# A change to a kernel

A Trainium2 kernel in raw Bass. Each change is traced through the code before it is run; then its result is given, and at the end why.

## The inputs

From the reference program:

~~~python
kernel_name = 'mk_flamingo_gated_d2_seqx_r8_975eb1'
~~~

The reference program's inputs, by name, type and shape:

~~~text
x: float32 [8, 128, 128]
ctx_1024: float32 [8, 128, 128]
g_xattn: float32 [2]
g_ffn: float32 [2]
L0_xattn_w_q: float32 [128, 128]
L0_xattn_b_q: float32 [128]
L0_xattn_w_k: float32 [128, 128]
L0_xattn_b_k: float32 [128]
L0_xattn_w_v: float32 [128, 128]
L0_xattn_b_v: float32 [128]
L0_xattn_w_o: float32 [128, 128]
L0_xattn_b_o: float32 [128]
L0_ffn_w_gate: float32 [512, 128]
L0_ffn_w_up: float32 [512, 128]
L0_ffn_w_down: float32 [128, 512]
L1_xattn_Wq: float32 [128, 128]
L1_xattn_bq: float32 [128]
L1_xattn_Wk: float32 [128, 128]
L1_xattn_bk: float32 [128]
L1_xattn_Wv: float32 [128, 128]
L1_xattn_bv: float32 [128]
L1_xattn_Wo: float32 [128, 128]
L1_xattn_bo: float32 [128]
L1_ffn_Wg: float32 [16, 128]
L1_ffn_We_gate: float32 [16, 64, 128]
L1_ffn_We_up: float32 [16, 64, 128]
L1_ffn_We_down: float32 [16, 128, 64]
L1_ffn_Ws_gate: float32 [256, 128]
L1_ffn_Ws_up: float32 [256, 128]
L1_ffn_Ws_down: float32 [128, 256]
L1_ffn_Wsg: float32 [1, 128]
~~~

## The kernel

This version passes the check below. Parts that the changes do not touch are left out, as marked.

~~~python
from contextlib import ExitStack
import numpy as np
import concourse.bass as bass
from concourse import mybir
F32 = mybir.dt.float32
BF16 = mybir.dt.bfloat16
ALU = mybir.AluOpType
ACT = mybir.ActivationFunctionType
AX = mybir.AxisListType
B, S, D = 8, 128, 128
H, DK = 16, 8
NG, NJ = 8, 2
Q_PART = (0, 0, 1, 0, 2, 1, 1, 2)
K_PART = (0, 1, 0, 2, 0, 1, 2, 1)
NB = 4
VH = 8 * 128
DIAG = 128 + DK
INNER = 512
KEYS = 8
HALF = 4
NE, HID, SHARED = 16, 64, 256
NR = NE + 1
NC = (NE * HID + SHARED) // 128
SCALE = float(DK) ** -0.5
EPS = 1e-5
QMIN = 1e-5
MAGIC = 1.5 * 2.0 ** 23
MASKED = -1e30
A_WQ, A_WK, A_WV, A_WO, A_ID, A_BO, A_BV = (128 * k for k in range(7))
A_BQ, A_BK, A_GX, A_GF = 896, 897, 898, 900
A_COLS = 902
L_WQ, L_WK, L_WV, L_WO, L_SEES, L_BO, L_BQ = (128 * k for k in range(7))
L_BK, L_BV = 896, 897
L_COLS = 898
def build(nc, x, ctxT, aw, fw, lw, sel, ew, out):
    es = ExitStack()
    with es:
        def sb(name, shape, dt=F32):
            return es.enter_context(nc.sbuf_tensor(name, shape, dt))
        def sem(name):
            return es.enter_context(nc.semaphore(name))
        bank = [es.enter_context(nc.psum_tensor(f"bank{i}", [128, 512], F32)) for i in range(8)]
# ... lines 43 to 61 left out
        W = HALF * 128
        xn = sb("xn", [128, 2, W])
        xnT = sb("xnT", [128, 2, W])
        full = sb("full", [128, 4, W])
        rest1 = sb("rest1", [128, 4, W])
        parts = sb("parts", [128, 4, 3, W], BF16)
        qx = sb("qx", [128, NG, B * S], BF16)
        kx = sb("kx", [128, NG, NJ, B * S], BF16)
        mx = sb("mx", [128, NB, 4])
        sx = sb("sx", [128, NB, W])
        pr = sb("pr", [128, NB, W])
# ... lines 73 to 83 left out
        fdown = sb("fdown", [128, 1])
        fq32 = sb("fq32", [128, 3 * INNER])
        fq = sb("fq", [128, 3, INNER], BF16)
        kxf = kx[:, :, :, :].rearrange("p g j t -> p (g j t)").bitcast(F32)
        f_xn = kxf[:, 0:B * D]
        f_t = kxf[:, B * D:2 * B * D]
        f_xq = sb("f_xq", [128, B * D], BF16)
# ... lines 91 to 126 left out
        e_h = rest1[:, 0:2, :]
        names = """ld_x ld_c0 ld_c1 ld_a ld_f ld_l ld_s ld_e stored ident_ok const_ok gates_ok v_proj v_ok
            ln_stats0 ln_stats1 ln_mv0 ln_mv1 ln_ve0 ln_ve1 ln_rstd0 ln_rstd1
            a_xn a_xT a_xTs p_proj p_full p_hi p_r1 p_mid p_lo kx_zero kx_zero1
            packed_q0 packed_q1 packed_r0 packed_r1 packed_k0 packed_k1
            gbo_ok gbo3_ok x_bo x_bo3 vm_zero vm_ok a_vm a_S a_mx a_sub a_exp a_T a_Ts a_PV a_ls a_rl a_on a_y a_res
            w_abs w_sum w_mean w_clip w_scale w_deq w_r32 w_clipd w_q
            f_xn0 f_xn1 f_xstep f_deqr f_xqr f_xqTp f_xqTs f_gp f_up f_silr f_hr f_hstep f_htr f_hqr
# ... lines 135 to 138 left out
        sm = {n: sem(n) for n in names}
        block = es.enter_context(nc.Block())
        def diagonal(u, half):
            at = u * VH + 64 * half
            return vm[:, at:at + 8 * DIAG].rearrange("p (h e) -> p h e", e=DIAG)[:, :, 0:DK]
        def tok(t, n, w=128):
            return t[:, bass.ts(n, w)]
        def down_bank(n):
            return bank[6 if n >= HALF else 6 + n % 2]
        XSTEPS = 4
        STEPS2 = 4
        @block.sync
        def _(sp):
            sp.dma_start(x_all[:, :], x).then_inc(sm["ld_x"], 16)
            sp.dma_start(a[:, :], aw).then_inc(sm["ld_a"], 16)
            sp.dma_start(fws[:, :], fw).then_inc(sm["ld_f"], 16)
            for s in range(2):
                sp.wait_ge(sm["kx_zero1" if s else "kx_zero"], 2 - s)
                for part, done in enumerate(("p_hi", "p_mid", "p_lo")):
                    sp.wait_ge(sm[done], 2 * s + 1)
                    for r in (r for r in range(8) if K_PART[r] == part):
                        for j in range(NJ):
                            sp.dma_start(kx[16 * r + 8 * j:16 * r + 8 * j + 8, :, j, s * W:(s + 1) * W],
                                         parts[64 * j:64 * j + 64, 2 * s, part, :]).then_inc(sm[f"packed_k{s}"], 16)
                sp.wait_ge(sm["p_lo"], 2 * s + 2)
                for r in (r for r in range(8) if Q_PART[r] == 2):
                    sp.dma_start(qx[16 * r:16 * r + 16, :, s * W:(s + 1) * W],
                                 parts[:, 2 * s + 1, 2, :]).then_inc(sm[f"packed_r{s}"], 16)
            sp.dma_start(ews[:, :], ew).then_inc(sm["ld_e"], 16)
            for s in range(2):
                sp.wait_ge(sm["e_res"], s + 1)
                sp.dma_start(out[:, s * W:(s + 1) * W], x_all[:, s * W:(s + 1) * W]).then_inc(sm["stored"], 16)
            sp.wait_ge(sm["stored"], 32)
        @block.gpsimd
        def _(pool):
            nc.gpsimd.memset(identb[:, :], 0.0).then_inc(sm["ident_ok"], 1)
            nc.gpsimd.memset(maskb[:, :], 0.0).then_inc(sm["ident_ok"], 1)
            pool.wait_ge(sm["ident_ok"], 2)
            nc.gpsimd.affine_select(out=identb[:, :], in_=identb[:, :], compare_op=ALU.not_equal, fill=1.0,
                                    base=0, pattern=[[-1, 128]], channel_multiplier=1).then_inc(sm["ident_ok"], 1)
            nc.gpsimd.affine_select(out=maskb[:, :], in_=maskb[:, :], compare_op=ALU.is_ge, fill=MASKED,
                                    base=0, pattern=[[-1, 128]], channel_multiplier=1).then_inc(sm["ident_ok"], 1)
            nc.gpsimd.memset(ones_sq[:, :], 1.0).then_inc(sm["const_ok"], 1)
            nc.gpsimd.memset(mhalf[:, :], -0.5).then_inc(sm["const_ok"], 1)
            nc.gpsimd.memset(top2[:, :, :], 3e38).then_inc(sm["const_ok"], 1)
            pool.wait_ge(sm["const_ok"], 3)
            def rstd_of(r, s):
                hs = slice(s * HALF, (s + 1) * HALF)
                pool.wait_ge(sm[f"ln_mv{s}"], HALF * (r + 1))
                nc.gpsimd.tensor_scalar(ve[:, hs], mv[:, :].rearrange("p (b t) -> p b t", t=2)[:, hs, 1], EPS, None,
                                        ALU.add).then_inc(sm[f"ln_ve{s}"], 1)
                pool.wait_ge(sm[f"ln_ve{s}"], r + 1)
                nc.gpsimd.tensor_tensor(rstd[:, hs], ve[:, hs], mhalf[:, hs], ALU.pow).then_inc(sm[f"ln_rstd{s}"], 1)
            nc.gpsimd.memset(kx[:, 6:NG, :, 0:W].bitcast(F32), 0.0).then_inc(sm["kx_zero"], 1)
            nc.gpsimd.memset(vm[:, :], 0.0).then_inc(sm["vm_zero"], 1)
            rstd_of(0, 0)
            rstd_of(0, 1)
            pool.wait_ge(sm["vm_zero"], 1)
            for u in range(2):
                nc.gpsimd.memset(diagonal(u, 1 - u), 1.0).then_inc(sm["vm_ok"], 1)
            def pack_queries(s):
                for part, done in enumerate(("p_hi", "p_mid")):
                    pool.wait_ge(sm[done], 2 * s + 2)
                    for r in (r for r in range(8) if Q_PART[r] == part):
                        pool.dma_start(qx[16 * r:16 * r + 16, :, s * W:(s + 1) * W],
                                       parts[:, 2 * s + 1, part, :]).then_inc(sm[f"packed_q{s}"], 16)
            def split(m):
                pool.wait_ge(sm["p_full"], m + 1)
                nc.gpsimd.tensor_tensor(rest1[:, m, :], full[:, m, :], parts[:, m, 0, :],
                                        ALU.subtract).then_inc(sm["p_r1"], 1)
                pool.wait_ge(sm["p_r1"], m + 1)
                nc.gpsimd.tensor_copy(parts[:, m, 1, :], rest1[:, m, :]).then_inc(sm["p_mid"], 1)
                pool.wait_ge(sm["p_mid"], m + 1)
                nc.gpsimd.tensor_tensor(parts[:, m, 2, :], rest1[:, m, :], parts[:, m, 1, :],
                                        ALU.subtract).then_inc(sm["p_lo"], 1)
            pack_queries(0)
            pool.wait_ge(sm["gbo_ok"], 1)
            pool.wait_ge(sm["a_xn"], 2)
            nc.gpsimd.tensor_tensor(x_all[:, :].rearrange("p (b d) -> p b d", d=D),
                                    x_all[:, :].rearrange("p (b d) -> p b d", d=D),
                                    gbo[:, :].unsqueeze(1).to_broadcast([128, B, D]), ALU.add).then_inc(sm["x_bo"], 1)
            nc.gpsimd.memset(kx[:, :, :, W:2 * W].bitcast(F32), 0.0).then_inc(sm["kx_zero1"], 1)
            pool.wait_ge(sm["p_lo"], 2)
            split(2)
            split(3)
            pack_queries(1)
            pool.wait_ge(sm["w_scale"], 1)
            for m in range(3):
                nc.gpsimd.tensor_scalar(fq32[:, bass.ts(m, INNER)], fws[:, bass.ts(m, INNER)], fscale[:, m:m + 1],
                                        MAGIC, ALU.mult, ALU.add).then_inc(sm["w_r32"], 1)
            for m in range(3):
                pool.wait_ge(sm["w_r32"], m + 1)
                nc.gpsimd.tensor_scalar(fq32[:, bass.ts(m, INNER)], fq32[:, bass.ts(m, INNER)], MAGIC, 1.0,
                                        ALU.subtract, ALU.min).then_inc(sm["w_clipd"], 1)
            for m in range(3):
                pool.wait_ge(sm["w_clipd"], m + 1)
                nc.gpsimd.tensor_scalar(fq[:, m, :], fq32[:, bass.ts(m, INNER)], -1.0, None,
                                        ALU.max).then_inc(sm["w_q"], 1)
            rstd_of(1, 0)
            rstd_of(1, 1)
            pool.wait_ge(sm["ln_rstd1"], 2)
            for b in range(HALF, B):
                last = nc.gpsimd.tensor_scalar(tok(f_xn, b), tok(x_all, b), mv[:, 2 * b:2 * b + 1], rstd[:, b:b + 1],
                                               ALU.subtract, ALU.mult)
            last.then_inc(sm["f_xn1"], 1)
            pool.wait_ge(sm["gbo3_ok"], 1)
            def bias_into_x(s):
                pool.wait_ge(sm["n3r"], s + 1)
                xs = x_all[:, s * W:(s + 1) * W].rearrange("p (b d) -> p b d", d=D)
                nc.gpsimd.tensor_tensor(xs, xs, gbo3[:, :].unsqueeze(1).to_broadcast([128, HALF, D]),
                                        ALU.add).then_inc(sm["x_bo3"], 1)
            for s in range(2):
                rstd_of(2, s)
# ... lines 252 to 254 left out
        def _(act):
# ... lines 256 to 258 left out
            act.dma_start(sels[:, :], sel).then_inc(sm["ld_s"], 16)
            act.wait_ge(sm["ld_a"], 16)
            nc.scalar.activation(tg[:, :], a[:, A_GX:A_GX + 4], ACT.Tanh).then_inc(sm["gates_ok"], 1)
            act.wait_ge(sm["gates_ok"], 1)
            nc.scalar.activation(gbo[:, :], a[:, A_BO:A_BO + D], ACT.Copy, scale=tg[:, 0:1]).then_inc(sm["gbo_ok"], 1)
            def project_copy(m):
                bias = a[:, A_BQ:A_BQ + 1] if m % 2 else a[:, A_BK:A_BK + 1]
                act.wait_ge(sm["p_proj"], m + 1)
                nc.scalar.activation(parts[:, m, 0, :], bank[m][:, :], ACT.Identity, bias=bias).then_inc(sm["p_hi"], 1)
                nc.scalar.activation(full[:, m, :], bank[m][:, :], ACT.Identity, bias=bias).then_inc(sm["p_full"], 1)
            def xT_copy(s):
                act.wait_ge(sm["a_xT"], s + 1)
                nc.scalar.activation(xnT[:, s, :], bank[6 + s][:, :], ACT.Copy).then_inc(sm["a_xTs"], 1)
            project_copy(0)
            xT_copy(0)
            project_copy(1)
            project_copy(2)
            xT_copy(1)
            project_copy(3)
            act.wait_ge(sm["ld_l"], 16)
            nc.scalar.activation(gbo3[:, :], lws[:, L_BO:L_BO + D], ACT.Copy,
                                 scale=tg[:, 1:2]).then_inc(sm["gbo3_ok"], 1)
            def sums_copy(n, u):
                act.wait_ge(sm["a_PV"], 4 * n + 2 * u + 2)
                nc.scalar.activation(lsum[64 * u:64 * u + 64, :], bank[6 + u][64 - 64 * u:128 - 64 * u, 0:S],
                                     ACT.Copy).then_inc(sm["a_ls"], 1)
            def exp(n, j, first=False):
                act.wait_ge(sm["a_sub"], 4 * n + j + 1)
                if not first:
                    act.wait_ge(sm["a_T"], 4 * n + j - 3)
                nc.scalar.activation(pr[:, j, :], sx[:, j, :], ACT.Exp, scale=SCALE).then_inc(sm["a_exp"], 1)
            def masked_values(n, u, first=False):
                if not first:
                    act.wait_ge(sm["a_PV"], 4 * n - 2 + 2 * u)
                nc.scalar.activation(diagonal(u, u), values[:, bass.ds(n * D + 64 * u, 64)]
                                     .rearrange("p (h e) -> p h e", e=DK), ACT.Copy).then_inc(sm["a_vm"], 1)
            def kq_copy(s):
                act.wait_ge(sm["kqp"], s + 1)
                nc.scalar.activation(kq[:, s, :], bank[s][:, :], ACT.Copy).then_inc(sm["kqs"], 1)
            def vo_copy(s):
                act.wait_ge(sm["vop"], s + 1)
                nc.scalar.activation(vo[:, s, :], bank[2 + s][:, :], ACT.Copy).then_inc(sm["vos"], 1)
            def attn(n, first, last):
                def pT_copy(j):
                    act.wait_ge(sm["a_T"], 4 * n + j + 1)
                    if not first or j >= 2:
                        act.wait_ge(sm["a_PV"], 4 * n + j - 1)
                    nc.scalar.activation(pT[:, j % 2, :], bank[4 + j % 2][:, :], ACT.Copy).then_inc(sm["a_Ts"], 1)
                pT_copy(0)
                exp(n, 3, first)
                pT_copy(1)
                masked_values(n, 1, first)
                if not last:
                    exp(n + 1, 0)
                if last:
                    kq_copy(0)
                pT_copy(2)
                if not last:
                    exp(n + 1, 1)
                else:
                    kq_copy(1)
                pT_copy(3)
                sums_copy(n, 0)
                if not last:
                    masked_values(n + 1, 0)
                    exp(n + 1, 2)
                else:
                    nc.scalar.activation(table[:, 0:1], tg[:, 0:1], ACT.Silu)
                    vo_copy(0)
                    vo_copy(1)
                sums_copy(n, 1)
# ... lines 330 to 332 left out
            act.wait_ge(sm["vm_ok"], 2)
            masked_values(0, 0, True)
            attn(0, True, False)
            with act.Fori(1, B - 1) as n:
                attn(n, False, False)
            attn(B - 1, False, True)
            def xqT_copy(s):
                act.wait_ge(sm["f_xqTp"], s + 1)
                nc.scalar.activation(f_xqT[:, s * W:(s + 1) * W], bank[5 * (1 - s)][:, :].bitcast(BF16)[:, 0:W],
                                     ACT.Copy).then_inc(sm["f_xqTs"], 1)
            def silu(n):
                u = n % 2
                act.wait_ge(sm["f_gp"], n + 1)
                nc.scalar.activation(f_sil[:, u, :], bank[1 + u][:, :], ACT.Silu,
                                     scale=f_deq[:, 0, bass.ds(n, 1)]).then_inc(sm["f_silr"], 1)
            def hidden_scale(n):
                u = n % 2
                act.wait_ge(sm["f_hstep"], STEPS2 * n + 3)
                nc.scalar.activation(f_ht[:, u, :], f_h[:, u, :], ACT.Identity,
                                     scale=f_ah[:, n, 2:3]).then_inc(sm["f_htr"], 1)
            def hT_copy(n):
                u = n % 2
                act.wait_ge(sm["f_hTp"], n + 1)
                nc.scalar.activation(f_hqT[:, u, :], bank[5][:, :].bitcast(BF16)[:, 0:INNER],
                                     ACT.Copy).then_inc(sm["f_hTs"], 1)
            def xT3_copy(s):
                act.wait_ge(sm["t3p"], s + 1)
                nc.scalar.activation(nT3[:, s, :], bank[7][:, :], ACT.Copy).then_inc(sm["t3s"], 1)
            def exp3(s):
                act.wait_ge(sm["s3r"], s + 1)
                nc.scalar.activation(p3[:, s, :], s3[:, s, :], ACT.Exp, scale=SCALE).then_inc(sm["p3r"], 1)
            def pT3_copy(s):
                act.wait_ge(sm["pt3p"], s + 1)
                nc.scalar.activation(pT3[:, s, :], bank[7][:, :], ACT.Copy).then_inc(sm["pt3s"], 1)
            def xT4_copy(s):
                act.wait_ge(sm["t4p"], s + 1)
                nc.scalar.activation(nT4[:, s, :], bank[5 + 2 * s][:, :], ACT.Copy).then_inc(sm["t4s"], 1)
# ... lines 370 to 374 left out
            def router_exp(s):
                act.wait_ge(sm["r_le"], 2 * s + 2)
                nc.scalar.activation(ex[:, s * HALF:(s + 1) * HALF, :], le[:, s * HALF:(s + 1) * HALF, :],
                                     ACT.Exp).then_inc(sm["r_ex"], 1)
            def wT_copy(s):
                act.wait_ge(sm["wTp"], s + 1)
                nc.scalar.activation(wT[:, s * W:(s + 1) * W], bank[5 + 2 * s][:, :].bitcast(BF16)[0:3 * NR, 0:W],
                                     ACT.Copy).then_inc(sm["wTs"], 1)
# ... lines 383 to 438 left out
        def _(dve):
            V = nc.vector
            def aggregate(r, s):
                dve.wait_ge(sm[f"ln_stats{s}"], HALF * (r + 1))
                for b in range(s * HALF, (s + 1) * HALF):
                    V.bn_aggr(mv[:, 2 * b:2 * b + 2], stats[:, 6 * b:6 * b + 6]).then_inc(sm[f"ln_mv{s}"], 1)
            def wait_rstd(r, s):
                dve.wait_ge(sm[f"ln_mv{s}"], HALF * (r + 1))
                dve.wait_ge(sm[f"ln_rstd{s}"], r + 1)
            def normalize(dst, n):
                return V.tensor_scalar(dst, tok(x_all, n), mv[:, bass.ds(2 * n, 1)], rstd[:, bass.ds(n, 1)],
                                       ALU.subtract, ALU.mult)
            V.memset(kx[:, 0:6, :, 0:W].bitcast(F32), 0.0).then_inc(sm["kx_zero"], 1)
            dve.wait_ge(sm["ld_x"], 16)
            for s in range(2):
                for b in range(s * HALF, (s + 1) * HALF):
                    V.bn_stats(stats[:, 6 * b:6 * b + 6], x_all[:, b * D:(b + 1) * D]).then_inc(sm[f"ln_stats{s}"], 1)
                aggregate(0, s)
            def normalize_half(s):
                wait_rstd(0, s)
                for b in range(HALF):
                    last = normalize(xn[:, s, b * D:(b + 1) * D], HALF * s + b)
                last.then_inc(sm["a_xn"], 1)
            def split(m):
                dve.wait_ge(sm["p_full"], m + 1)
                V.tensor_tensor(rest1[:, m, :], full[:, m, :], parts[:, m, 0, :], ALU.subtract).then_inc(sm["p_r1"], 1)
                dve.wait_ge(sm["p_r1"], m + 1)
                V.tensor_copy(parts[:, m, 1, :], rest1[:, m, :]).then_inc(sm["p_mid"], 1)
                dve.wait_ge(sm["p_mid"], m + 1)
                V.tensor_tensor(parts[:, m, 2, :], rest1[:, m, :], parts[:, m, 1, :],
                                ALU.subtract).then_inc(sm["p_lo"], 1)
            def layer1_masked(s):
                for p, done, b, product, bias in (("k3p", "k3s", 6, kb, L_BK), ("v3p", "v3s", 4, vb, L_BV)):
                    dve.wait_ge(sm[p], s + 1)
                    V.scalar_tensor_tensor(product[:, s, :].rearrange("p (b t) -> p b t", b=HALF),
                                           bank[b + s][:, :].rearrange("p (b t) -> p b t", b=HALF),
                                           lws[:, bias:bias + 1],
                                           lws[:, L_SEES:L_SEES + S].unsqueeze(1).to_broadcast([128, HALF, S]),
                                           ALU.add, ALU.mult).then_inc(sm[done], 1)
            normalize_half(0)
            split(0)
            normalize_half(1)
            split(1)
            dve.wait_ge(sm["ld_f"], 16)
            V.tensor_reduce(fabs[:, :], fws[:, :].rearrange("p (m n) -> p m n", m=3), AX.X, ALU.add,
                            apply_absolute_value=True).then_inc(sm["w_abs"], 1)
            for s in range(2):
                dve.wait_ge(sm["v_proj"], s + 1)
                V.tensor_tensor(values[:, s * W:(s + 1) * W].rearrange("p (b d) -> p b d", d=D),
                                bank[4 + s][:, :].rearrange("p (b d) -> p b d", d=D),
                                a[:, A_BV:A_BV + D].unsqueeze(1).to_broadcast([128, HALF, D]),
                                ALU.add).then_inc(sm["v_ok"], 1)
            dve.wait_ge(sm["ld_l"], 16)
            layer1_masked(0)
            dve.wait_ge(sm["w_sum"], 1)
            V.tensor_scalar(fmean[:, :], bank[0][:, 0:3], 1.0 / (INNER * D), None, ALU.mult).then_inc(sm["w_mean"], 1)
            dve.wait_ge(sm["w_mean"], 1)
            V.tensor_scalar(fclip[:, :], fmean[:, :], QMIN, None, ALU.max).then_inc(sm["w_clip"], 1)
            dve.wait_ge(sm["w_clip"], 1)
            V.reciprocal(fscale[:, :], fclip[:, :]).then_inc(sm["w_scale"], 1)
            V.tensor_tensor(fdown[:, :], fclip[:, 2:3], tg[:, 2:3], ALU.mult).then_inc(sm["w_deq"], 1)
            layer1_masked(1)
            def heads_out(n):
                dve.wait_ge(sm["a_ls"], 2 * n + 2)
                V.reciprocal(rl[:, :], lsum[:, :]).then_inc(sm["a_rl"], 1)
                dve.wait_ge(sm["a_rl"], n + 1)
                for u in range(2):
                    V.tensor_tensor(oT[64 * u:64 * u + 64, :], bank[6 + u][64 * u:64 * u + 64, 0:S],
                                    rl[64 * u:64 * u + 64, :], ALU.mult).then_inc(sm["a_on"], 1)
            def residual(n):
                dve.wait_ge(sm["a_y"], n + 1)
                V.scalar_tensor_tensor(tok(x_all, n), bank[7][:, S:2 * S], tg[:, 0:1], tok(x_all, n),
                                       ALU.mult, ALU.add).then_inc(sm["a_res"], 1)
            def layer_stats(n, s):
                dve.wait_ge(sm["a_res"], n + 1)
                V.bn_stats(tok(stats, n, 6), tok(x_all, n)).then_inc(sm[f"ln_stats{s}"], 1)
            def attn(n, before, before2, half=0):
                def top(j):
                    dve.wait_ge(sm["a_S"], 4 * n + j + 1)
                    V.tensor_reduce(mx[:, j, :], bank[j][:, :].rearrange("p (h k) -> p h k", h=4), AX.X,
                                    ALU.max).then_inc(sm["a_mx"], 1)
                def sub(j):
                    dve.wait_ge(sm["a_mx"], 4 * n + j + 1)
                    if before:
                        dve.wait_ge(sm["a_exp"], 4 * n + j - 3)
                    V.tensor_tensor(sx[:, j, :].rearrange("p (h k) -> p h k", h=4),
                                    bank[j][:, :].rearrange("p (h k) -> p h k", h=4),
                                    mx[:, j, :].unsqueeze(2).to_broadcast([128, 4, S]),
                                    ALU.subtract).then_inc(sm["a_sub"], 1)
                top(0)
                sub(0)
                top(1)
                if before2:
                    residual(n - 2)
                sub(1)
                top(2)
                if before2:
                    layer_stats(n - 2, half)
                sub(2)
                top(3)
                sub(3)
                if before:
                    heads_out(n - 1)
            dve.wait_ge(sm["x_bo"], 1)
            attn(0, False, False)
            attn(1, True, False)
            with dve.Fori(2, HALF + 2) as n:
                attn(n, True, True, 0)
            with dve.Fori(HALF + 2, B) as n:
                attn(n, True, True, 1)
            aggregate(1, 0)
            residual(B - 2)
            layer_stats(B - 2, 1)
            def x_normalize(s):
                wait_rstd(1, s)
                for b in range(s * HALF, (s + 1) * HALF):
                    last = normalize(f_xn[:, b * D:(b + 1) * D], b)
                last.then_inc(sm[f"f_xn{s}"], 1)
            def x_quantize(s):
# ... lines 558 to 568 left out
                V.reciprocal(f_a[:, 2, hs], f_a[:, 1, hs]).then_inc(sm["f_xstep"], 1)
                V.tensor_scalar(f_deq[:, 0, hs], f_a[:, 1, hs], fclip[:, 0:1], None, ALU.mult).then_inc(sm["f_deqr"], 1)
                V.tensor_scalar(f_deq[:, 1, hs], f_a[:, 1, hs], fclip[:, 1:2], None, ALU.mult).then_inc(sm["f_deqr"], 1)
                dve.wait_ge(sm["f_xstep"], at(4))
                V.tensor_tensor(seqs(f_t), seqs(f_xn), f_a[:, 2, hs].unsqueeze(2).to_broadcast([128, HALF, D]),
# ... lines 574 to 584 left out
            def ffn_residual(n):
                dve.wait_ge(sm["f_yp"], n + 1)
                V.scalar_tensor_tensor(tok(x_all, n), down_bank(n)[:, 0:D], f_ah[:, n, 3:4], tok(x_all, n),
                                       ALU.mult, ALU.add).then_inc(sm["f_res"], 1)
            def ffn_stats(n):
                dve.wait_ge(sm["f_res"], n + 1)
                V.bn_stats(tok(stats, n, 6), tok(x_all, n)).then_inc(sm[f"ln_stats{n // HALF}"], 1)
# ... lines 592 to 759 left out
        def _(pe):
            mm = nc.tensor.matmul
            pe.wait_ge(sm["ld_a"], 16)
            pe.wait_ge(sm["const_ok"], 3)
            def q_proj(s):
                pe.wait_ge(sm["a_xn"], s + 1)
                for b in range(HALF):
                    last = nc.tensor.transpose(bank[6 + s][:, b * S:(b + 1) * S], xn[:, s, b * D:(b + 1) * D], ident)
                last.then_inc(sm["a_xT"], 1)
                pe.wait_ge(sm["a_xTs"], s + 1)
                mm(bank[2 * s + 1][:, :], a[:, A_WQ:A_WQ + D], xnT[:, s, :], start=True, stop=True)\
                    .then_inc(sm["p_proj"], 1)
            def k_proj(s):
                pe.wait_ge(sm[f"ld_c{s}"], 16)
                mm(bank[2 * s][:, :], a[:, A_WK:A_WK + D], cT[:, s * W:(s + 1) * W], start=True, stop=True)\
                    .then_inc(sm["p_proj"], 1)
            k_proj(0)
            q_proj(0)
            k_proj(1)
# ... lines 779 to 785 left out
            for s in range(2):
                if s == 1:
                    pe.wait_ge(sm["w_abs"], 1)
                    pe.wait_ge(sm["p_full"], 1)
                    mm(bank[0][:, 0:3], ones_sq[:, :], fabs[:, :], start=True, stop=True).then_inc(sm["w_sum"], 1)
                pe.wait_ge(sm["a_xTs"], s + 1)
                mm(bank[6 + s][:, :], lws[:, L_WK:L_WK + D], cT[:, s * W:(s + 1) * W],
                   start=True, stop=True).then_inc(sm["k3p"], 1)
# ... lines 794 to 796 left out
            def y_proj(n):
                pe.wait_ge(sm["a_on"], 2 * n + 2)
                mm(bank[7][:, S:2 * S], oT[:, :], a[:, A_WO:A_WO + D], start=True, stop=True).then_inc(sm["a_y"], 1)
            def score(n, j, first):
                if not first:
                    pe.wait_ge(sm["a_sub"], 4 * n + j - 3)
                else:
                    pe.wait_ge(sm["p_full"], j + 1)
                mm(bank[j][:, :], identb[:, :], maskb[:, :].unsqueeze(1).to_broadcast([128, 4, S]),
                   start=True, stop=False)
                for t in range(2):
                    last = mm(bank[j][:, t * 2 * S:(t + 1) * 2 * S], qx[:, 2 * j + t, bass.ts(n, S)],
                              kx[:, 2 * j + t, :, bass.ts(n, S)], start=False, stop=(t == 1))
                last.then_inc(sm["a_S"], 1)
            def keys_times_queries(s):
                pe.wait_ge(sm["a_sub"], 4 * B - 3 + s)
                mm(bank[s][:, :], lws[:, L_WQ:L_WQ + D], kb[:, s, :], start=True, stop=True).then_inc(sm["kqp"], 1)
            def values_times_outputs(s):
                pe.wait_ge(sm["a_sub"], 4 * B - 1 + s)
                for b in range(HALF):
                    last = mm(bank[2 + s][:, b * D:(b + 1) * D], vb[:, s, b * S:(b + 1) * S],
                              lws[:, L_WO:L_WO + D], start=True, stop=True)
                last.then_inc(sm["vop"], 1)
            def attn(n, first, last_one):
                def next_score(j):
                    if not last_one:
                        score(n + 1, j, False)
                    else:
                        (keys_times_queries, values_times_outputs)[j // 2](j % 2)
                def transposes(j):
                    pe.wait_ge(sm["a_exp"], 4 * n + j + 1)
                    if not first or j >= 2:
                        pe.wait_ge(sm["a_Ts"], 4 * n + j - 1)
                    for g in range(4):
                        last = nc.tensor.transpose(bank[4 + j % 2][:, g * S:(g + 1) * S],
                                                   pr[:, j, g * S:(g + 1) * S], ident)
                    last.then_inc(sm["a_T"], 1)
                def pv(j):
                    u = j // 2
                    pe.wait_ge(sm["a_Ts"], 4 * n + j + 1)
                    if j % 2 == 0:
                        pe.wait_ge(sm["a_vm"], 2 * n + u + 1)
                        if not first:
                            if u == 0:
                                pe.wait_ge(sm["a_on"], 2 * n - 1)
                            else:
                                pe.wait_ge(sm["a_res"], n)
                    for g in range(4):
                        h = 4 * j + g
                        last = mm(bank[6 + u][:, 0:S], vm[:, h * 128:(h + 1) * 128], pT[:, j % 2, g * S:(g + 1) * S],
                                  start=(h % 8 == 0), stop=(h % 8 == 7))
                    last.then_inc(sm["a_PV"], 1)
                transposes(0)
                next_score(0)
                transposes(1)
                next_score(1)
                pv(0)
                if not first:
                    y_proj(n - 1)
                transposes(2)
                next_score(2)
                pv(1)
                transposes(3)
                next_score(3)
                pv(2)
                pv(3)
            pe.wait_ge(sm["ident_ok"], 4)
            pe.wait_ge(sm["w_mean"], 1)
            pe.wait_ge(sm["packed_k0"], 16 * 16)
            pe.wait_ge(sm["packed_q0"], 16 * 6)
            pe.wait_ge(sm["packed_r0"], 16 * 2)
            for j in range(NB):
                score(0, j, True)
            pe.wait_ge(sm["k3s"], 2)
            pe.wait_ge(sm["v3s"], 2)
            attn(0, True, False)
            with pe.Fori(1, HALF - 1) as n:
                attn(n, False, False)
            pe.wait_ge(sm["packed_k1"], 16 * 16)
            pe.wait_ge(sm["packed_q1"], 16 * 6)
            pe.wait_ge(sm["packed_r1"], 16 * 2)
            with pe.Fori(HALF - 1, B - 1) as n:
                attn(n, False, False)
            attn(B - 1, False, True)
            def xq_transposes(s):
                pe.wait_ge(sm["f_xqr"], s + 1)
                for b in range(s * HALF, (s + 1) * HALF):
                    c = b - s * HALF
                    last = nc.tensor.transpose(bank[5 * (1 - s)][:, :].bitcast(BF16)[:, c * S:(c + 1) * S],
                                               f_xq[:, b * D:(b + 1) * D], identb[:, :])
                last.then_inc(sm["f_xqTp"], 1)
            pe.wait_ge(sm["a_Ts"], 4 * B)
            xq_transposes(0)
            def gate_up(n):
# ... lines 891 to 894 left out
                for m, done in enumerate(("f_gp", "f_up")):
                    mm(bank[1 + 2 * m + u][:, :], f_xqT[:, bass.ts(n, S)], fq[:, m, :],
                       start=True, stop=True).then_inc(sm[done], 1)
            def h_transposes(n):
                u = n % 2
# ... lines 900 to 917 left out
            def each(s, f):
                for b in range(HALF):
                    last = f(b, slice(b * S, (b + 1) * S))
                return last
            def x3_transposes(s):
                pe.wait_ge(sm["n3r"], s + 1)
                each(s, lambda b, c: nc.tensor.transpose(bank[7][:, c], n3[:, s, c], ident)).then_inc(sm["t3p"], 1)
            def scores3_bias(s):
                if s == 1:
                    pe.wait_ge(sm["t3s"], 2)
                mm(bank[7 * s][:, :], lws[:, L_BQ:L_BQ + 128], kb[:, s, :], start=True, stop=False)
            def scores3(s):
                pe.wait_ge(sm["t3s"], s + 1)
                each(s, lambda b, c: mm(bank[7 * s][:, c], nT3[:, s, c], kq[:, s, c],
                                        start=False, stop=(b == HALF - 1))).then_inc(sm["s3p"], 1)
            def p3_transposes(s):
                pe.wait_ge(sm["pn3r"], s + 1)
                each(s, lambda b, c: nc.tensor.transpose(bank[7][:, c], pn3[:, s, c], ident)).then_inc(sm["pt3p"], 1)
            def y3_proj(s):
                pe.wait_ge(sm["pt3s"], s + 1)
                each(s, lambda b, c: mm(bank[7][:, c], pT3[:, s, c], vo[:, s, c],
                                        start=True, stop=True)).then_inc(sm["y3p"], 1)
# ... lines 940 to 955 left out
            def expert(c):
                return [ews[:, (3 * c + m) * 128:(3 * c + m + 1) * 128] for m in range(3)]
# ... lines 958 to 1041 left out
def kernel(**inputs):
    import concourse.bacc as bacc
    import ml_dtypes
    from concourse.bass_utils import run_bass_kernel_spmd
    i = {k: np.asarray(v) for k, v in inputs.items()}
    f32 = np.float32
    def jdg(w):
        return w.reshape(NG, NJ, DK, -1).transpose(1, 2, 0, 3).reshape(D, -1)
    def all_rows(v):
        return np.broadcast_to(v.reshape(1, -1), (128, v.size))
    def chunks(w):
        return w.reshape(-1, 128, D).transpose(2, 0, 1)
    def down_chunks(w):
        return w.T.reshape(-1, 128, D).transpose(1, 0, 2)
    x = i["x"].transpose(1, 0, 2).reshape(S, B * D)
    ctxT = i["ctx_1024"].transpose(2, 0, 1).reshape(D, B * S)
    aw = np.concatenate([
        jdg(i["L0_xattn_w_q"]).T, jdg(i["L0_xattn_w_k"]).T, i["L0_xattn_w_v"].T, i["L0_xattn_w_o"].T,
        np.eye(128, dtype=f32), all_rows(i["L0_xattn_b_o"]), all_rows(i["L0_xattn_b_v"]),
        jdg(i["L0_xattn_b_q"]), jdg(i["L0_xattn_b_k"]),
        all_rows(i["g_xattn"]), all_rows(i["g_ffn"])], axis=1)
    fw = np.concatenate([i["L0_ffn_w_gate"].T, i["L0_ffn_w_up"].T,
                         down_chunks(i["L0_ffn_w_down"]).reshape(128, INNER)], axis=1)
    sees = (np.arange(D)[:, None] // DK == np.arange(S)[None, :] % H).astype(f32)
# ... lines 1066 to 1070 left out
    sel = np.tile((np.arange(NR)[:, None] == owner[None, :]), (3, 1)).astype(ml_dtypes.bfloat16)
# ... lines 1072 to 1080 left out
    args = {k[3:]: nc.dram_tensor(k, v.shape, mybir.dt.from_np(v.dtype), kind="ExternalInput").ap()
            for k, v in arrays.items()}
    out = nc.dram_tensor("out_x", (S, B * D), F32, kind="ExternalOutput").ap()
# ... lines 1084 to 1087 left out
~~~

## The check

Each version is built for the chip and then run in the instruction-level simulator with its race detector on. The run must end, and the outputs must be finite and agree with the reference within bounds. A version can fail by a data race, a semaphore race, a deadlock, NaN or inf, wrong values, a read of memory that it has not written, or a refusal by the build. The simulator fills memory that was never written with NaN and refuses most reads of bytes that still belong to an earlier tile. The race detector takes semaphore waits and drains, with what follows from them, as order. Queue order serves between TensorE's matmuls and transposes, except in the row-tile case below; on another engine it does not order a compute instruction's write after an earlier compute instruction's read, whatever the distance. It also counts as data races, when nothing orders them, two engines on one PSUM bank and 32-partition quadrant, reads included; two matmuls from different row tiles of one tiling mode into one bank and quadrant; and two Pool instructions in which different Q7 cores both read or both write the same 16 partitions, the cores being counted from each operand's start partition. A wait on an engine's compute instruction covers its earlier compute instructions. Most reads of SBUF or PSUM bytes last written under another tensor's name are refused, padding included.

## Change 1, to the kernel above

~~~diff
--- before.py
+++ after.py
@@ -9,10 +9,8 @@
 AX = mybir.AxisListType
 B, S, D = 8, 128, 128
 H, DK = 16, 8
-NG, NJ = 8, 2
-Q_PART = (0, 0, 1, 0, 2, 1, 1, 2)
-K_PART = (0, 1, 0, 2, 0, 1, 2, 1)
 NB = 4
+HG = H // NB
 VH = 8 * 128
 DIAG = 128 + DK
 INNER = 512
@@ -28,7 +26,8 @@
 MASKED = -1e30
 A_WQ, A_WK, A_WV, A_WO, A_ID, A_BO, A_BV = (128 * k for k in range(7))
 A_BQ, A_BK, A_GX, A_GF = 896, 897, 898, 900
-A_COLS = 902
+A_MK = 902
+A_COLS = 906
 L_WQ, L_WK, L_WV, L_WO, L_SEES, L_BO, L_BQ = (128 * k for k in range(7))
 L_BK, L_BV = 896, 897
 L_COLS = 898
@@ -64,9 +63,9 @@
         xnT = sb("xnT", [128, 2, W])
         full = sb("full", [128, 4, W])
         rest1 = sb("rest1", [128, 4, W])
-        parts = sb("parts", [128, 4, 3, W], BF16)
-        qx = sb("qx", [128, NG, B * S], BF16)
-        kx = sb("kx", [128, NG, NJ, B * S], BF16)
+        qT = sb("qT", [128, B * S])
+        km = sb("km", [128, B, HG, S])
+        kT = sb("kT", [128, B * S])
         mx = sb("mx", [128, NB, 4])
         sx = sb("sx", [128, NB, W])
         pr = sb("pr", [128, NB, W])
@@ -84,7 +83,7 @@
         fdown = sb("fdown", [128, 1])
         fq32 = sb("fq32", [128, 3 * INNER])
         fq = sb("fq", [128, 3, INNER], BF16)
-        kxf = kx[:, :, :, :].rearrange("p g j t -> p (g j t)").bitcast(F32)
+        kxf = sb("ffn_work", [128, 5 * B * D])
         f_xn = kxf[:, 0:B * D]
         f_t = kxf[:, B * D:2 * B * D]
         f_xq = sb("f_xq", [128, B * D], BF16)
@@ -127,8 +126,7 @@
         e_h = rest1[:, 0:2, :]
         names = """ld_x ld_c0 ld_c1 ld_a ld_f ld_l ld_s ld_e stored ident_ok const_ok gates_ok v_proj v_ok
             ln_stats0 ln_stats1 ln_mv0 ln_mv1 ln_ve0 ln_ve1 ln_rstd0 ln_rstd1
-            a_xn a_xT a_xTs p_proj p_full p_hi p_r1 p_mid p_lo kx_zero kx_zero1
-            packed_q0 packed_q1 packed_r0 packed_r1 packed_k0 packed_k1
+            a_xn a_xT a_xTs k_proj q_proj q_ok k_ok km_ok
             gbo_ok gbo3_ok x_bo x_bo3 vm_zero vm_ok a_vm a_S a_mx a_sub a_exp a_T a_Ts a_PV a_ls a_rl a_on a_y a_res
             w_abs w_sum w_mean w_clip w_scale w_deq w_r32 w_clipd w_q
             f_xn0 f_xn1 f_xstep f_deqr f_xqr f_xqTp f_xqTs f_gp f_up f_silr f_hr f_hstep f_htr f_hqr
@@ -152,18 +150,7 @@
             sp.dma_start(x_all[:, :], x).then_inc(sm["ld_x"], 16)
             sp.dma_start(a[:, :], aw).then_inc(sm["ld_a"], 16)
             sp.dma_start(fws[:, :], fw).then_inc(sm["ld_f"], 16)
-            for s in range(2):
-                sp.wait_ge(sm["kx_zero1" if s else "kx_zero"], 2 - s)
-                for part, done in enumerate(("p_hi", "p_mid", "p_lo")):
-                    sp.wait_ge(sm[done], 2 * s + 1)
-                    for r in (r for r in range(8) if K_PART[r] == part):
-                        for j in range(NJ):
-                            sp.dma_start(kx[16 * r + 8 * j:16 * r + 8 * j + 8, :, j, s * W:(s + 1) * W],
-                                         parts[64 * j:64 * j + 64, 2 * s, part, :]).then_inc(sm[f"packed_k{s}"], 16)
-                sp.wait_ge(sm["p_lo"], 2 * s + 2)
-                for r in (r for r in range(8) if Q_PART[r] == 2):
-                    sp.dma_start(qx[16 * r:16 * r + 16, :, s * W:(s + 1) * W],
-                                 parts[:, 2 * s + 1, 2, :]).then_inc(sm[f"packed_r{s}"], 16)
+            sp.wait_ge(sm["ld_f"], 16)
             sp.dma_start(ews[:, :], ew).then_inc(sm["ld_e"], 16)
             for s in range(2):
                 sp.wait_ge(sm["e_res"], s + 1)
@@ -189,39 +176,17 @@
                                         ALU.add).then_inc(sm[f"ln_ve{s}"], 1)
                 pool.wait_ge(sm[f"ln_ve{s}"], r + 1)
                 nc.gpsimd.tensor_tensor(rstd[:, hs], ve[:, hs], mhalf[:, hs], ALU.pow).then_inc(sm[f"ln_rstd{s}"], 1)
-            nc.gpsimd.memset(kx[:, 6:NG, :, 0:W].bitcast(F32), 0.0).then_inc(sm["kx_zero"], 1)
             nc.gpsimd.memset(vm[:, :], 0.0).then_inc(sm["vm_zero"], 1)
             rstd_of(0, 0)
             rstd_of(0, 1)
             pool.wait_ge(sm["vm_zero"], 1)
             for u in range(2):
                 nc.gpsimd.memset(diagonal(u, 1 - u), 1.0).then_inc(sm["vm_ok"], 1)
-            def pack_queries(s):
-                for part, done in enumerate(("p_hi", "p_mid")):
-                    pool.wait_ge(sm[done], 2 * s + 2)
-                    for r in (r for r in range(8) if Q_PART[r] == part):
-                        pool.dma_start(qx[16 * r:16 * r + 16, :, s * W:(s + 1) * W],
-                                       parts[:, 2 * s + 1, part, :]).then_inc(sm[f"packed_q{s}"], 16)
-            def split(m):
-                pool.wait_ge(sm["p_full"], m + 1)
-                nc.gpsimd.tensor_tensor(rest1[:, m, :], full[:, m, :], parts[:, m, 0, :],
-                                        ALU.subtract).then_inc(sm["p_r1"], 1)
-                pool.wait_ge(sm["p_r1"], m + 1)
-                nc.gpsimd.tensor_copy(parts[:, m, 1, :], rest1[:, m, :]).then_inc(sm["p_mid"], 1)
-                pool.wait_ge(sm["p_mid"], m + 1)
-                nc.gpsimd.tensor_tensor(parts[:, m, 2, :], rest1[:, m, :], parts[:, m, 1, :],
-                                        ALU.subtract).then_inc(sm["p_lo"], 1)
-            pack_queries(0)
             pool.wait_ge(sm["gbo_ok"], 1)
             pool.wait_ge(sm["a_xn"], 2)
             nc.gpsimd.tensor_tensor(x_all[:, :].rearrange("p (b d) -> p b d", d=D),
                                     x_all[:, :].rearrange("p (b d) -> p b d", d=D),
                                     gbo[:, :].unsqueeze(1).to_broadcast([128, B, D]), ALU.add).then_inc(sm["x_bo"], 1)
-            nc.gpsimd.memset(kx[:, :, :, W:2 * W].bitcast(F32), 0.0).then_inc(sm["kx_zero1"], 1)
-            pool.wait_ge(sm["p_lo"], 2)
-            split(2)
-            split(3)
-            pack_queries(1)
             pool.wait_ge(sm["w_scale"], 1)
             for m in range(3):
                 nc.gpsimd.tensor_scalar(fq32[:, bass.ts(m, INNER)], fws[:, bass.ts(m, INNER)], fscale[:, m:m + 1],
@@ -261,20 +226,23 @@
             nc.scalar.activation(tg[:, :], a[:, A_GX:A_GX + 4], ACT.Tanh).then_inc(sm["gates_ok"], 1)
             act.wait_ge(sm["gates_ok"], 1)
             nc.scalar.activation(gbo[:, :], a[:, A_BO:A_BO + D], ACT.Copy, scale=tg[:, 0:1]).then_inc(sm["gbo_ok"], 1)
-            def project_copy(m):
-                bias = a[:, A_BQ:A_BQ + 1] if m % 2 else a[:, A_BK:A_BK + 1]
-                act.wait_ge(sm["p_proj"], m + 1)
-                nc.scalar.activation(parts[:, m, 0, :], bank[m][:, :], ACT.Identity, bias=bias).then_inc(sm["p_hi"], 1)
-                nc.scalar.activation(full[:, m, :], bank[m][:, :], ACT.Identity, bias=bias).then_inc(sm["p_full"], 1)
+            def k_copy(s):
+                act.wait_ge(sm["k_proj"], s + 1)
+                nc.scalar.activation(kT[:, s * W:(s + 1) * W], bank[2 * s][:, :], ACT.Identity,
+                                     bias=a[:, A_BK:A_BK + 1]).then_inc(sm["k_ok"], 1)
+            def q_copy(s):
+                act.wait_ge(sm["q_proj"], s + 1)
+                nc.scalar.activation(qT[:, s * W:(s + 1) * W], bank[2 * s + 1][:, :], ACT.Identity,
+                                     bias=a[:, A_BQ:A_BQ + 1]).then_inc(sm["q_ok"], 1)
             def xT_copy(s):
                 act.wait_ge(sm["a_xT"], s + 1)
                 nc.scalar.activation(xnT[:, s, :], bank[6 + s][:, :], ACT.Copy).then_inc(sm["a_xTs"], 1)
-            project_copy(0)
+            k_copy(0)
             xT_copy(0)
-            project_copy(1)
-            project_copy(2)
+            q_copy(0)
+            k_copy(1)
             xT_copy(1)
-            project_copy(3)
+            q_copy(1)
             act.wait_ge(sm["ld_l"], 16)
             nc.scalar.activation(gbo3[:, :], lws[:, L_BO:L_BO + D], ACT.Copy,
                                  scale=tg[:, 1:2]).then_inc(sm["gbo3_ok"], 1)
@@ -333,7 +301,7 @@
             act.wait_ge(sm["vm_ok"], 2)
             masked_values(0, 0, True)
             attn(0, True, False)
-            with act.Fori(1, B - 1) as n:
+            for n in range(1, B - 1):
                 attn(n, False, False)
             attn(B - 1, False, True)
             def xqT_copy(s):
@@ -448,7 +416,6 @@
             def normalize(dst, n):
                 return V.tensor_scalar(dst, tok(x_all, n), mv[:, bass.ds(2 * n, 1)], rstd[:, bass.ds(n, 1)],
                                        ALU.subtract, ALU.mult)
-            V.memset(kx[:, 0:6, :, 0:W].bitcast(F32), 0.0).then_inc(sm["kx_zero"], 1)
             dve.wait_ge(sm["ld_x"], 16)
             for s in range(2):
                 for b in range(s * HALF, (s + 1) * HALF):
@@ -459,14 +426,12 @@
                 for b in range(HALF):
                     last = normalize(xn[:, s, b * D:(b + 1) * D], HALF * s + b)
                 last.then_inc(sm["a_xn"], 1)
-            def split(m):
-                dve.wait_ge(sm["p_full"], m + 1)
-                V.tensor_tensor(rest1[:, m, :], full[:, m, :], parts[:, m, 0, :], ALU.subtract).then_inc(sm["p_r1"], 1)
-                dve.wait_ge(sm["p_r1"], m + 1)
-                V.tensor_copy(parts[:, m, 1, :], rest1[:, m, :]).then_inc(sm["p_mid"], 1)
-                dve.wait_ge(sm["p_mid"], m + 1)
-                V.tensor_tensor(parts[:, m, 2, :], rest1[:, m, :], parts[:, m, 1, :],
-                                ALU.subtract).then_inc(sm["p_lo"], 1)
+            def k_masked(s):
+                dve.wait_ge(sm["k_ok"], s + 1)
+                for v in range(HG):
+                    V.tensor_scalar(km[:, HALF * s:HALF * (s + 1), v, :],
+                                    kT[:, s * W:(s + 1) * W].rearrange("p (b t) -> p b t", b=HALF),
+                                    a[:, A_MK + v:A_MK + v + 1], None, ALU.mult).then_inc(sm["km_ok"], 1)
             def layer1_masked(s):
                 for p, done, b, product, bias in (("k3p", "k3s", 6, kb, L_BK), ("v3p", "v3s", 4, vb, L_BV)):
                     dve.wait_ge(sm[p], s + 1)
@@ -476,9 +441,9 @@
                                            lws[:, L_SEES:L_SEES + S].unsqueeze(1).to_broadcast([128, HALF, S]),
                                            ALU.add, ALU.mult).then_inc(sm[done], 1)
             normalize_half(0)
-            split(0)
+            k_masked(0)
             normalize_half(1)
-            split(1)
+            k_masked(1)
             dve.wait_ge(sm["ld_f"], 16)
             V.tensor_reduce(fabs[:, :], fws[:, :].rearrange("p (m n) -> p m n", m=3), AX.X, ALU.add,
                             apply_absolute_value=True).then_inc(sm["w_abs"], 1)
@@ -528,23 +493,23 @@
                 top(0)
                 sub(0)
                 top(1)
-                if before2:
-                    residual(n - 2)
                 sub(1)
                 top(2)
-                if before2:
-                    layer_stats(n - 2, half)
                 sub(2)
                 top(3)
                 sub(3)
+                if before2:
+                    residual(n - 2)
                 if before:
                     heads_out(n - 1)
+                if before2:
+                    layer_stats(n - 2, half)
             dve.wait_ge(sm["x_bo"], 1)
             attn(0, False, False)
             attn(1, True, False)
-            with dve.Fori(2, HALF + 2) as n:
+            for n in range(2, HALF + 2):
                 attn(n, True, True, 0)
-            with dve.Fori(HALF + 2, B) as n:
+            for n in range(HALF + 2, B):
                 attn(n, True, True, 1)
             aggregate(1, 0)
             residual(B - 2)
@@ -768,11 +733,11 @@
                 last.then_inc(sm["a_xT"], 1)
                 pe.wait_ge(sm["a_xTs"], s + 1)
                 mm(bank[2 * s + 1][:, :], a[:, A_WQ:A_WQ + D], xnT[:, s, :], start=True, stop=True)\
-                    .then_inc(sm["p_proj"], 1)
+                    .then_inc(sm["q_proj"], 1)
             def k_proj(s):
                 pe.wait_ge(sm[f"ld_c{s}"], 16)
                 mm(bank[2 * s][:, :], a[:, A_WK:A_WK + D], cT[:, s * W:(s + 1) * W], start=True, stop=True)\
-                    .then_inc(sm["p_proj"], 1)
+                    .then_inc(sm["k_proj"], 1)
             k_proj(0)
             q_proj(0)
             k_proj(1)
@@ -786,7 +751,7 @@
             for s in range(2):
                 if s == 1:
                     pe.wait_ge(sm["w_abs"], 1)
-                    pe.wait_ge(sm["p_full"], 1)
+                    pe.wait_ge(sm["k_ok"], 1)
                     mm(bank[0][:, 0:3], ones_sq[:, :], fabs[:, :], start=True, stop=True).then_inc(sm["w_sum"], 1)
                 pe.wait_ge(sm["a_xTs"], s + 1)
                 mm(bank[6 + s][:, :], lws[:, L_WK:L_WK + D], cT[:, s * W:(s + 1) * W],
@@ -797,17 +762,16 @@
             def y_proj(n):
                 pe.wait_ge(sm["a_on"], 2 * n + 2)
                 mm(bank[7][:, S:2 * S], oT[:, :], a[:, A_WO:A_WO + D], start=True, stop=True).then_inc(sm["a_y"], 1)
-            def score(n, j, first):
+            def score_mask(n, j, first):
                 if not first:
                     pe.wait_ge(sm["a_sub"], 4 * n + j - 3)
-                else:
-                    pe.wait_ge(sm["p_full"], j + 1)
                 mm(bank[j][:, :], identb[:, :], maskb[:, :].unsqueeze(1).to_broadcast([128, 4, S]),
                    start=True, stop=False)
-                for t in range(2):
-                    last = mm(bank[j][:, t * 2 * S:(t + 1) * 2 * S], qx[:, 2 * j + t, bass.ts(n, S)],
-                              kx[:, 2 * j + t, :, bass.ts(n, S)], start=False, stop=(t == 1))
-                last.then_inc(sm["a_S"], 1)
+            def scores(n):
+                for j in range(NB):
+                    rows = slice(32 * j, 32 * j + 32)
+                    mm(bank[j][:, :], qT[rows, n * S:(n + 1) * S], km[rows, n, :, :].rearrange("p v t -> p (v t)"),
+                       start=False, stop=True).then_inc(sm["a_S"], 1)
             def keys_times_queries(s):
                 pe.wait_ge(sm["a_sub"], 4 * B - 3 + s)
                 mm(bank[s][:, :], lws[:, L_WQ:L_WQ + D], kb[:, s, :], start=True, stop=True).then_inc(sm["kqp"], 1)
@@ -818,9 +782,11 @@
                               lws[:, L_WO:L_WO + D], start=True, stop=True)
                 last.then_inc(sm["vop"], 1)
             def attn(n, first, last_one):
-                def next_score(j):
+                def next_mask(j):
                     if not last_one:
-                        score(n + 1, j, False)
+                        score_mask(n + 1, j, False)
+                        if j == NB - 1:
+                            scores(n + 1)
                     else:
                         (keys_times_queries, values_times_outputs)[j // 2](j % 2)
                 def transposes(j):
@@ -847,35 +813,30 @@
                                   start=(h % 8 == 0), stop=(h % 8 == 7))
                     last.then_inc(sm["a_PV"], 1)
                 transposes(0)
-                next_score(0)
+                next_mask(0)
                 transposes(1)
-                next_score(1)
+                next_mask(1)
                 pv(0)
                 if not first:
                     y_proj(n - 1)
                 transposes(2)
-                next_score(2)
+                next_mask(2)
                 pv(1)
+                next_mask(3)
                 transposes(3)
-                next_score(3)
                 pv(2)
                 pv(3)
             pe.wait_ge(sm["ident_ok"], 4)
             pe.wait_ge(sm["w_mean"], 1)
-            pe.wait_ge(sm["packed_k0"], 16 * 16)
-            pe.wait_ge(sm["packed_q0"], 16 * 6)
-            pe.wait_ge(sm["packed_r0"], 16 * 2)
+            pe.wait_ge(sm["km_ok"], 2 * HG)
+            pe.wait_ge(sm["q_ok"], 2)
             for j in range(NB):
-                score(0, j, True)
+                score_mask(0, j, True)
+            scores(0)
             pe.wait_ge(sm["k3s"], 2)
             pe.wait_ge(sm["v3s"], 2)
             attn(0, True, False)
-            with pe.Fori(1, HALF - 1) as n:
-                attn(n, False, False)
-            pe.wait_ge(sm["packed_k1"], 16 * 16)
-            pe.wait_ge(sm["packed_q1"], 16 * 6)
-            pe.wait_ge(sm["packed_r1"], 16 * 2)
-            with pe.Fori(HALF - 1, B - 1) as n:
+            for n in range(1, B - 1):
                 attn(n, False, False)
             attn(B - 1, False, True)
             def xq_transposes(s):
@@ -1045,8 +1006,6 @@
     from concourse.bass_utils import run_bass_kernel_spmd
     i = {k: np.asarray(v) for k, v in inputs.items()}
     f32 = np.float32
-    def jdg(w):
-        return w.reshape(NG, NJ, DK, -1).transpose(1, 2, 0, 3).reshape(D, -1)
     def all_rows(v):
         return np.broadcast_to(v.reshape(1, -1), (128, v.size))
     def chunks(w):
@@ -1055,11 +1014,12 @@
         return w.T.reshape(-1, 128, D).transpose(1, 0, 2)
     x = i["x"].transpose(1, 0, 2).reshape(S, B * D)
     ctxT = i["ctx_1024"].transpose(2, 0, 1).reshape(D, B * S)
+    of_group = (np.arange(D)[:, None] // DK % HG == np.arange(HG)[None, :]).astype(f32)
     aw = np.concatenate([
-        jdg(i["L0_xattn_w_q"]).T, jdg(i["L0_xattn_w_k"]).T, i["L0_xattn_w_v"].T, i["L0_xattn_w_o"].T,
+        i["L0_xattn_w_q"].T, i["L0_xattn_w_k"].T, i["L0_xattn_w_v"].T, i["L0_xattn_w_o"].T,
         np.eye(128, dtype=f32), all_rows(i["L0_xattn_b_o"]), all_rows(i["L0_xattn_b_v"]),
-        jdg(i["L0_xattn_b_q"]), jdg(i["L0_xattn_b_k"]),
-        all_rows(i["g_xattn"]), all_rows(i["g_ffn"])], axis=1)
+        i["L0_xattn_b_q"].reshape(D, 1), i["L0_xattn_b_k"].reshape(D, 1),
+        all_rows(i["g_xattn"]), all_rows(i["g_ffn"]), of_group], axis=1)
     fw = np.concatenate([i["L0_ffn_w_gate"].T, i["L0_ffn_w_up"].T,
                          down_chunks(i["L0_ffn_w_down"]).reshape(128, INNER)], axis=1)
     sees = (np.arange(D)[:, None] // DK == np.arange(S)[None, :] % H).astype(f32)
~~~

### Trace

1. Hunks in order.
- Constants: `NG, NJ, Q_PART, K_PART` go, `HG = 4` comes, `A_MK = 902`, `A_COLS = 906`.
- Buffers: `parts`, `qx`, `kx` go; `qT`, `km`, `kT` (all F32) come; `kxf` becomes its own tensor `ffn_work`.
- Semaphores: the `p_*`, `kx_zero*`, `packed_*` names go; `k_proj q_proj q_ok k_ok km_ok` come.
- SP: packing DMAs go, a wait on `ld_f` comes before `ews`.
- Pool: memsets of `kx`, `pack_queries` and `split` go.
- ACT: `k_copy`, `q_copy`; the `Fori` becomes a Python loop.
- DVE: `k_masked` replaces `split`; `residual` and `layer_stats` move behind `sub(3)`; loops are unrolled.
- PE: `score` becomes `score_mask` plus `scores`; `next_mask(3)` moves before `transposes(3)`; initial waits change.
- Host: no `jdg`, and `of_group` is appended to `aw`.

2. Columns of `aw`. Seven blocks of 128 give 896, then b_q at 896, b_k at 897, g_xattn 898-899, g_ffn 900-901, `of_group` 902-905. That ends at 906 = `A_COLS`. The tanh on `A_GX:A_GX+4` still covers 898-901 only.

3. Space. Removed per partition: `parts` 12 KiB, `qx` 16, `kx` 32. Added: `qT` 4, `km` 8·4·128·4 = 16, `kT` 4, `ffn_work` 20. The total shrinks by 16 KiB. Views of `kxf` in left-out lines cannot be measured; the printed ones end at column 2048 of 5120.

4. Values. Row d belongs to head d//8; rows 32j..32j+31 hold heads 4j..4j+3. `km[:, b, v, :]` is k times (d//8 % 4 == v), so `scores` column block v of bank j is head 4j+v. `pv` uses `h = 4 * j + g`, which agrees. The old order 2·(2j+t)+jj gave the same head. The scale stays in `exp`; the mask is still added first. The maths holds.

5. Legality of `scores`. Operands are F32 [32,128] and [32,512], both at partition 32j. The Trainium skill's TensorE page allows row tiles starting at 0/32/64/96, and 512 fp32 columns fill exactly one bank. `km[rows, n, :, :]` is contiguous over v,t. `start=False` follows the mask's `start=True` on the same bank and all four quadrants, so it accumulates.

6. Do row tiles collide? The four score matmuls go to banks 0, 1, 2, 3, one bank per row tile. In one bank only a full-row mask matmul and one 32-row matmul meet; these are of different tiling modes, and the check names different row tiles of one mode. The remaining question is `a_S`: four tiles increment it, and `top(0)` waits for 4n+1. Could tile 1's increment meet that? The TensorE page states that matmuls start and finish in program order even when tiles run together, so the first increment is j=0's. A detector stricter than that would be a residual risk.

7. `k_masked`. `k_ok` follows `k_copy` on ACT, which follows `act.wait_ge(sm["ld_a"], 16)`; this covers the DVE reads of `a` and of `kT`. Shapes are [128,4,128] on both sides. `km_ok` reaches 8, and PE waits `2 * HG` = 8. `q_ok` 2 covers `qT`.

8. First use of banks 0-3 by the masks. Bank 2 was read by `k_copy(1)`, covered through `km_ok`; banks 1 and 3 by `q_copy`, covered by `q_ok` 2; bank 0 by `w_mean`, waited for. The `w_sum` matmul into bank 0 waits `k_ok` 1, after `k_copy(0)` read it. Parts of the v projection are left out.

9. Start-up cycles. ACT order is k0, xT0, q0, k1, xT1, q1; PE issues k0, q0, k1. DVE gives `a_xn` 1 before it waits `k_ok` 1, and `a_xn` 2 before `k_ok` 2. No loop. `fdown` reads `tg`: the `k_ok` wait on ACT covers the earlier tanh.

10. Does delaying `scores(n+1)` deadlock? ACT in `attn(n)` meets `exp(n+1, 0)` before `pT_copy(2)`, and it needs sub(0) of n+1, hence `scores(n+1)`. PE gets there after `pv(1)`, which needs `a_Ts` 4n+2: `pT_copy(1)`, earlier on ACT. `transposes(2)` needs `a_exp` 4n+3, issued in the previous ACT trip, and `a_Ts` 4n+1. `next_mask(3)` needs `a_sub` 4n+4. With `scores` before `transposes(3)`, which would not need to wait on `pT_copy(2)` (it waits `a_Ts` 4n+2), the chain is free.

11. Does the late `residual` deadlock? PE `pv(2)` of n waits `a_res` n, from `residual(n-1)`, in DVE trip n+1 after sub(3) of n+1. That needs `scores(n+1)`, already issued before `pv(2)`, and `a_exp` 4n+4, from `exp(n,3)` right after `pT_copy(0)`. `residual(n-1)` needs `y_proj(n-1)`, issued after `pv(0)` of n. That needs `heads_out(n-1)` in DVE trip n, behind `residual(n-2)`, whose `y_proj(n-2)` is in PE trip n-1.

12. `heads_out(n-1)` needs `a_ls` 2n, hence pv(3) of n-1, hence `a_res` n-1 = `residual(n-2)`, now just before it on DVE. The order residual then heads_out is the one that works. n=1: `pv(2)` waits `a_res` 1, given in DVE trip 2. n=7: `a_res` 7 comes from `residual(6)` after the loop; `aggregate(1, 0)` ahead of it waits `ln_stats0` 8, and trips 2..5 supply 4 on top of 4. Closed.

13. Bank 7. `residual(n-2)` reads it between `y_proj(n-2)` and `pv(2)` of n-1, which waits `a_res` n-1. `y_proj(n-1)` waits both `a_on`, after the sums copy and the head reads. No two engines meet there.

14. WAR on DVE. `mx[:, j]` is rewritten after `a_S`, whose mask waited `a_sub` of the last reader. `rl` and `oT` are rewritten after `a_ls`, behind pv(3), which follows `y_proj`'s `a_on` wait on PE. `stats` in `layer_stats`: aggregate's reads come before `ln_rstd`, waited for. For `mv`, normalize's reads are followed by `a_xn`, Pool's `x_bo` and the DVE wait on it.

15. Last trip. `values_times_outputs(1)` now precedes `transposes(3)` and waits `a_sub` 32; sub(3) of trip 7 needs only `exp(6,3)`. ACT reaches `kq_copy(0)` after `pT_copy(1)`, with `kqp` already issued. Fine.

16. Removed blocks. Pool's `x_bo` keeps its waits on `gbo_ok` and `a_xn`; the `fq32` work waits `w_scale`, which implies `ld_f`. `f_xn` lies in fresh memory, so no wait on `kx` readers is needed. Where `ews` lies is left out. `rest1` has no early writer now; `e_h` is its printed view.

17. Forecast: no fault was found. The riskiest new access is the set of row-tiled score matmuls sharing `a_S`; one bank per tile through `bank[j]`, together with in-order matmul completion, closes it. The kernel should pass.

Verdict before the run: it passes the check (chance of passing: 77 in 100).

### Result

The version passed the check. It also gave the right result on a Trainium2 chip.

## Why change 1 passed

A near version failed with a data race:

~~~text
PsumBankConflict: PSUM bank conflict (core 0): DVE READ(bank0) and the earlier Activation READ(bank0) both use PSUM bank 0, partitions 0-31, and nothing orders them: the earlier instruction is Activation instruction #8 and engine DVE is only synchronized with Activation instructions through #0.
Prior Instruction I-155 : ACT Activation out=[dt.float32@km_set+128:[[4096, 128], [512, 4], [1, 128]]] in=[dt.float32@bank0_set:[[512, 128], [1, 512]], dt.float32@bkm_set+1:[[4, 128], [1, 1]], dt.float32@a_set+903:[[906, 128], [1, 1]], 0] func=ActivationFunctionType.Identity  update:S[km_act]++1
[cut]
~~~

From that version to this one (the hunks that bear on the fault; 5 others are left out):

~~~diff
--- before.py
+++ after.py
@@ -227,12 +227,8 @@
             act.wait_ge(sm["gates_ok"], 1)
             nc.scalar.activation(gbo[:, :], a[:, A_BO:A_BO + D], ACT.Copy, scale=tg[:, 0:1]).then_inc(sm["gbo_ok"], 1)
-            def k_masked(s):
+            def k_copy(s):
                 act.wait_ge(sm["k_proj"], s + 1)
-                act.wait_ge(sm["bkm_ok"], 1)
-                for v in range(2):
-                    nc.scalar.activation(km[:, HALF * s:HALF * (s + 1), v, :],
-                                         bank[2 * s][:, :].rearrange("p (b t) -> p b t", b=HALF), ACT.Identity,
-                                         scale=a[:, A_MK + v:A_MK + v + 1],
-                                         bias=bkm[:, v:v + 1]).then_inc(sm["km_act"], 1)
+                nc.scalar.activation(kT[:, s * W:(s + 1) * W], bank[2 * s][:, :], ACT.Identity,
+                                     bias=a[:, A_BK:A_BK + 1]).then_inc(sm["k_ok"], 1)
             def q_copy(s):
                 act.wait_ge(sm["q_proj"], s + 1)
@@ -435,10 +428,9 @@
                 last.then_inc(sm["a_xn"], 1)
             def k_masked(s):
-                dve.wait_ge(sm["k_proj"], s + 1)
-                for v in range(2, HG):
+                dve.wait_ge(sm["k_ok"], s + 1)
+                for v in range(HG):
                     V.tensor_scalar(km[:, HALF * s:HALF * (s + 1), v, :],
-                                    bank[2 * s][:, :].rearrange("p (b t) -> p b t", b=HALF),
-                                    a[:, A_BK:A_BK + 1], a[:, A_MK + v:A_MK + v + 1],
-                                    ALU.add, ALU.mult).then_inc(sm["km_dve"], 1)
+                                    kT[:, s * W:(s + 1) * W].rearrange("p (b t) -> p b t", b=HALF),
+                                    a[:, A_MK + v:A_MK + v + 1], None, ALU.mult).then_inc(sm["km_ok"], 1)
             def layer1_masked(s):
                 for p, done, b, product, bias in (("k3p", "k3s", 6, kb, L_BK), ("v3p", "v3s", 4, vb, L_BV)):
@@ -760,6 +752,5 @@
                 if s == 1:
                     pe.wait_ge(sm["w_abs"], 1)
-                    pe.wait_ge(sm["km_act"], 2)
-                    pe.wait_ge(sm["km_dve"], 2)
+                    pe.wait_ge(sm["k_ok"], 1)
                     mm(bank[0][:, 0:3], ones_sq[:, :], fabs[:, :], start=True, stop=True).then_inc(sm["w_sum"], 1)
                 pe.wait_ge(sm["a_xTs"], s + 1)
~~~

The deciding rule is the check's and the PSUM page's: two engines may not touch one bank and 32-partition quadrant unordered, reads included.

Banks 0 and 2 are the exposed places (the message names bank 0), because their projected keys must reach four masked copies in `km`. Here only ACT reads `bank[2 * s]` for this: `k_copy` writes `kT`, and DVE's `dve.wait_ge(sm["k_ok"], s + 1)` precedes four `tensor_scalar` reads of `kT` in SBUF. DVE's later read of bank 0, for `fmean`, follows `w_sum`, whose matmul waits `k_ok` 1.

In the near version, both engines read the bank directly. ACT waited `k_proj` and `bkm_ok` and made copies 0 and 1; DVE waited `k_proj` alone and made copies 2 and 3. The message's I-155 writes `km_set+128` with `bkm_set+1` and `a_set+903`, so it is ACT's copy `v = 1` for `s = 0`. DVE was synchronized with ACT only through #0, not #8. The DVE instruction is not named; likely it is `k_masked(0)`.

The page measured ScalarE-read against VectorE-read collisions on trn2, so the conflict could matter there; the near version on a chip is not run. This version passed on a chip.

The trace in hindsight. Steps 7 and 8 decided it: step 7 has `k_masked` read `kT` after `k_ok`, and step 8 lists the bank readers and their waits. Neither states that two reads of one bank conflict, and step 17 ranked the row tiles riskier. Recounted: the space shrinks by 60 − 44 = 16 KiB, `km_ok` reaches 8, `ln_stats0` 8, the last `a_sub` 32.

The pass settles step 6's doubt about four row tiles sharing `a_S` for the checker; the chip run gave the right result too. Steps 3, 8 and 16 leaned in part on left-out lines and said so; step 9 did so without saying it, since the call of the last `q_proj` is not printed.

To carry over. When a change splits the evacuation of one PSUM bank between ScalarE and VectorE, check that a wait orders their accesses to the same 32-partition quadrant even if both only read; one engine copying to SBUF, with the other waiting on that copy, removes the conflict.
